# A change to a kernel

A Trainium2 kernel in raw Bass. Each change is traced through the code before it is run; then its result is given, and at the end why.

## The inputs

The reference program's inputs, by name, type and shape:

~~~text
L0_attn_a_x: float32 [4, 1024, 128]
L0_attn_a_wq: float32 [128, 128]
L0_attn_a_aq: float32 [16, 128]
L0_attn_a_bq: float32 [128, 16]
L0_attn_a_wk: float32 [128, 128]
L0_attn_a_ak: float32 [16, 128]
L0_attn_a_bk: float32 [128, 16]
L0_attn_a_wv: float32 [128, 128]
L0_attn_a_av: float32 [16, 128]
L0_attn_a_bv: float32 [128, 16]
L0_attn_a_wo: float32 [128, 128]
L0_attn_a_ao: float32 [16, 128]
L0_attn_a_bo: float32 [128, 16]
L0_attn_b_Wq: float32 [128, 128]
L0_attn_b_bq: float32 [128]
L0_attn_b_Wkd: float32 [128, 64]
L0_attn_b_bkd: float32 [64]
L0_attn_b_Wku: float32 [32, 256]
L0_attn_b_bku: float32 [256]
L0_attn_b_Wo: float32 [128, 128]
L0_attn_b_bo: float32 [128]
L0_ffn_router_w: float32 [8, 128]
L0_ffn_w1: float32 [8, 512, 128]
L0_ffn_w2: float32 [8, 128, 512]
~~~

## The kernel

This version passes the check below. Parts that the changes do not touch are left out, as marked.

~~~python
from contextlib import ExitStack
import concourse.bass as bass
from concourse import mybir
ALU = mybir.AluOpType
ACT = mybir.ActivationFunctionType
AX = mybir.AxisListType
F32 = mybir.dt.float32
BF16 = mybir.dt.bfloat16
U32 = mybir.dt.uint32
I32 = mybir.dt.int32
P = 128
D = 128
B = 4
S = 1024
NT = B * S
TILES = NT // P
H = 16
HD = D // H
EPS = 1e-5
NEG = -1e30
HG = 4
ROWG = 2
SLOTS = HG // ROWG
GROUPS = B * (H // HG)
QB = S // P
CH = 512
PARTS = 3
VW = 32
LARGE = [(0, 2), (1, 1), (2, 0), (0, 1), (1, 0), (0, 0)]
SMALL = [(1, 2), (2, 1), (2, 2)]
LROWS = len(LARGE) * HD
SROWS = len(SMALL) * HD
MROW = SROWS
AROWS = LROWS
E_N = 8
FF = 512
FC = FF // P
PAIRS = 2 * TILES
STEP = 8
UNROLL = 8
XTILES = -(-((PAIRS * P + E_N * (P - 1)) // P) // UNROLL) * UNROLL
UNITS = [(0, 0), (0, 3), (0, 2), (0, 1),
         (1, 0), (1, 1), (1, 2), (1, 3), (1, 7), (1, 6), (1, 5), (1, 4)]
NU = len(UNITS)
NDIAG = sum(j >= 4 * c for c, j in UNITS)
LAST = {c: max(u for u, (cc, _) in enumerate(UNITS) if cc == c) for c in (0, 1)}
LOW_KEYS_LAST = UNITS.index((1, 3))
PBUF = 4
LAG = 2
def unit_cols(u):
    c, j = UNITS[u]
    q0 = max(P * j, CH * c)
    return q0, CH * (c + 1) - q0
WAYS = 6
BY_DIAGONAL, BY_PAST = 3, 4
POSITIONS = (0, 2, 1, 3)
def max_steps():
    steps = []
    for half in range(2):
# ... lines 60 to 63 left out
        steps += [("diagonal", half, None, s) for s in range(SLOTS)]
    return steps
STEPS = max_steps()
BANKS = ROWG * len(STEPS)
LOW_STEPS = sum(half == 0 for _, half, _, _ in STEPS)
# ... lines 69 to 122 stand in the diff
class Norm:
    def __init__(self, nc, ctx, tag, x, xn, xnT, ident):
        sb = lambda n, s: ctx.enter_context(nc.sbuf_tensor(f"{tag}_{n}", s, F32))
        sem = lambda n: ctx.enter_context(nc.semaphore(f"{tag}_{n}"))
        self.nc, self.x, self.xn, self.xnT, self.ident = nc, x, xn, xnT, ident
        self.stats = sb("stats", [P, TILES, 6])
        self.mv = sb("mv", [P, TILES, 2])
        self.rstd = sb("rstd", [P, TILES])
        self.v, self.w = sb("v", [P, 4]), sb("w", [P, 4])
        self.bits = ctx.enter_context(nc.sbuf_tensor(f"{tag}_bits", [P, 4], I32))
        self.bank = [ctx.enter_context(nc.psum_tensor(f"{tag}_xT{i}", [P, CH], F32)) for i in range(2)]
        self.steps, self.xn_ready, self.xn_pool = sem("norm_steps"), sem("xn_ready"), sem("xn_pool")
        self.turned, self.copied = sem("turned"), sem("copied")
        self.sems = [self.steps, self.xn_ready, self.xn_pool, self.turned, self.copied]
    def normalise(self, dve, c, between=lambda i: None):
# ... lines 138 to 153 left out
        for i in range(NEWTON):
# ... lines 155 to 157 left out
            nc.vector.tensor_tensor(w, y, y, ALU.mult).then_inc(self.steps, 1)
            between(3 * i + 3)
            dve.wait_ge(self.steps, done + 1)
            nc.vector.scalar_tensor_tensor(out=w, in0=w, scalar=-0.5, in1=v, op0=ALU.mult,
                                           op1=ALU.mult).then_inc(self.steps, 1)
# ... lines 163 to 169 left out
    def scale(self, engine, c, tiles, done):
        for t in (4 * c + i for i in tiles):
            engine.tensor_scalar(self.xn[:, t, :], self.x[:, t, :], self.mv[:, t, 0:1], self.rstd[:, t:t + 1],
                                 ALU.subtract, ALU.mult).then_inc(done, 1)
# ... lines 174 to 179 left out
    def turn(self, pe, c):
        nc = self.nc
        self.wait_xn(pe, c + 1)
        if c >= 2:
            pe.wait_ge(self.copied, c - 1)
        for i in range(4):
            last = nc.tensor.transpose(self.bank[c % 2][:, i * P:(i + 1) * P], self.xn[:, 4 * c + i, :], self.ident[:])
        last.then_inc(self.turned, 1)
    def copy(self, act, c):
        act.wait_ge(self.turned, c + 1)
        self.nc.scalar.activation(self.xnT[:, c * CH:(c + 1) * CH], self.bank[c % 2][:], ACT.Copy).then_inc(self.copied, 1)
class Adder:
    def __init__(self, nc, ctx, tag, x, gate, y_dram, buffers):
        self.buffers = buffers
        sem = lambda n: ctx.enter_context(nc.semaphore(f"{tag}_{n}"))
        self.nc, self.x, self.gate, self.y_dram = nc, x, gate, y_dram
        self.y = [ctx.enter_context(nc.sbuf_tensor(f"{tag}_y{i}", [P, 2, 4, D], F32)) for i in range(self.buffers)]
        self.loaded = [sem(f"y_loaded{i}") for i in range(self.buffers)]
        self.scaled, self.first_added, self.added = sem("scaled"), sem("first_added"), sem("added")
        self.sems = [*self.loaded, self.scaled, self.first_added, self.added]
# ... lines 200 to 206 left out
    def scale(self, act, c):
        act.wait_ge(self.loaded[c % self.buffers], 32 * (c // self.buffers + 1))
        y = self.y[c % self.buffers]
        for i in range(4):
            self.nc.scalar.activation(y[:, 0, i, :], y[:, 0, i, :], ACT.Copy,
                                      scale=self.gate[:, 0, 4 * c + i:4 * c + i + 1]).then_inc(self.scaled, 1)
# ... lines 213 to 225 left out
    for row, parts in enumerate(products):
# ... lines 227 to 244 left out
def project(nc, tag, x, xn, xnT, ident, x_in, results, v_sb, k, loaded, wq, wk,
            wv, bq, bk, bv, latent, spent):
    N = NT // CH
    with ExitStack() as ctx:
        sb = lambda n, s, d: ctx.enter_context(nc.sbuf_tensor(f"{tag}_{n}", s, d))
        sem = lambda n: ctx.enter_context(nc.semaphore(f"{tag}_{n}"))
        ps = lambda n: [ctx.enter_context(nc.psum_tensor(f"{tag}_{n}{i}", [P, CH], F32)) for i in range(2)]
        qk_bank, v_bank, l_bank = ps("qk"), ps("v"), ps("l")
        parts = [sb(f"parts{i}", [P, PARTS, CH], BF16) for i in range(4)]
        rest = [sb(f"rest{i}", [P, CH], F32) for i in range(2)]
        gl = [sb(f"gl{i}", [64, CH], F32) for i in range(2)] if latent else None
        norm = Norm(nc, ctx, tag, x, xn, xnT, ident)
# ... lines 257 to 259 left out
        stored = [[sem(f"stored{s}_{i}") for i in range(2)] for s in range(2)]
# ... lines 261 to 387 left out
        def _(sp):
            for c in range(adder.buffers if adder else 0):
                adder.load(sp, c)
            for c in range(N):
                if c == 4:
                    for s in range(2):
                        for i in range(2):
                            sp.wait_ge(stored[s][i], 16 * STORES[s])
# ... lines 396 to 399 left out
                seq, half = divmod(c, S // CH)
                cols = slice(half * CH, (half + 1) * CH)
                for s, names in enumerate((("qL", "qS"), ("kL", "kS"))):
                    sp.wait_ge(third_done, 2 * c + s + 1)
                    for name, runs in zip(names, PLACES[s]):
                        for row, slot, n in runs:
                            sp.dma_start(k[name + "_dram"][seq, :, row:row + n, cols],
                                         parts[(2 * c + s) % 4][:, slot:slot + n, :]).then_inc(stored[s][c % 2], 16)
# ... lines 408 to 414 stand in the diff
    with ExitStack() as ctx:
        sb = lambda n, s, d: ctx.enter_context(nc.sbuf_tensor(f"{tag}_{n}", s, d))
        ps = lambda n, s: ctx.enter_context(nc.psum_tensor(f"{tag}_{n}", s, F32))
        sem = lambda n: ctx.enter_context(nc.semaphore(f"{tag}_{n}"))
        qL, qS, kL, kS, v = k["qL"], k["qS"], k["kL"], k["kS"], k["v"]
        prob = [sb(f"prob{i}", [P, HG, CH], F32) for i in range(PBUF)]
        ways = [sb(f"ways{i}", [P, ROWG, SLOTS, 4, WAYS], F32) for i in range(2)]
        mx = [sb(f"mx{i}", [P, ROWG, SLOTS * 4], F32) for i in range(2)]
        cut = [sb(f"cut{i}", [P, ROWG, PARTS, SLOTS * 4], BF16) for i in range(2)]
# ... lines 424 to 432 stand in the diff
        lo_loaded, hi_loaded = loaded
        v_set = sem("v_set")
        ring_ready, ring_free = sem("ring_ready"), sem("ring_free")
# ... lines 436 to 442 stand in the diff
            with eng.Fori(0, GROUPS // 2 - 1) as i:
                body(2 * i + 1, i, 1, False, False)
                body(2 * i + 2, i + 1, 0, False, False)
            body(GROUPS - 1, GROUPS // 2 - 1, 1, False, True)
        @block.sync
        def _(sp):
            def send(par, half):
                n = PARTS * SLOTS * 4
                for r in range(ROWG):
                    dst = qS[par][64 * r + MROW:64 * r + MROW + PARTS, half, :, :]
                    sp.dma_start(dst.rearrange("a s (i q) -> a (s i) q", q=P),
                                 mrow[half][n * r:n * (r + 1), :]).then_inc(m_loaded, 16)
            def load(g, par, half):
                load_group(nc, sp, k, loaded, g, par, half)
            load(1, 1, 0)
            load(1, 1, 1)
            sp.wait_ge(st_free, 1)
# ... lines 460 to 487 stand in the diff
        @block.gpsimd
        def _(pool):
# ... lines 490 to 496 stand in the diff
            def cut_max(n, half):
                parts = cut[half]
                pool.wait_ge(joined, n + 1)
                nc.gpsimd.tensor_tensor(parts[:, :, 0, :], mx[half][:], zero[:], ALU.add).then_inc(chain, 1)
                pool.wait_ge(chain, 3 * n + 1)
                nc.gpsimd.tensor_tensor(rest[:], mx[half][:], parts[:, :, 0, :], ALU.subtract).then_inc(chain, 1)
                pool.wait_ge(chain, 3 * n + 2)
                nc.gpsimd.tensor_tensor(parts[:, :, 1, :], rest[:], zero[:], ALU.add).then_inc(chain, 1)
                pool.wait_ge(chain, 3 * n + 3)
                nc.gpsimd.tensor_tensor(parts[:, :, 2, :], rest[:], parts[:, :, 1, :], ALU.subtract).then_inc(cut_done, 1)
            fill = pool.alloc_register(f"{tag}_fill")
            pool.reg_mov(fill, 0)
            nc.gpsimd.memset(zero[:], 0.0)
            values(0, 0)
# ... lines 511 to 517 stand in the diff
                            pool.wait_ge(pv_done, NU * g)
                        values(g + 1, 1 - par)
                    for what, x, y in ORDER[u]:
# ... lines 521 to 527 stand in the diff
                                                pattern=[[0, HG], [1, P]], channel_multiplier=-1
                                                ).then_inc(sel_done, 1)
# ... lines 530 to 552 stand in the diff
                        act.wait_ge(pv_done, NU * g + u - PBUF + 1)
                    for what, x, y in ORDER[u]:
                        if skipped((what, x, y), first, last):
                            continue
                        bank = (odd + at) % 2
                        if what == "scores":
                            act.wait_ge(st_ready, base + at + 1)
                            nc.scalar.activation(prob[u % PBUF][:, ROWG * x:ROWG * (x + 1), 0:n], st[bank][:, :, 0:n],
# ... lines 561 to 574 stand in the diff
            def maxima(par, step, at, bank):
                what, half, i, s = STEPS[step]
                q, kk, first = qL[par], kL[par], half * CH
                rows = [slice(64 * r, 64 * r + LROWS) for r in range(ROWG)]
                all64 = [slice(64 * r, 64 * r + 64) for r in range(ROWG)]
# ... lines 580 to 624 left out
            def st_wait(at):
                if not (isinstance(at, int) and at < 2):
                    pe.wait_ge(st_free, at - 1)
            def turn_max(n, half, at, bank):
                st_wait(at)
# ... lines 630 to 641 stand in the diff
                keys, queries = slice(j * P, (j + 1) * P), slice(q0 - c * CH, q0 - c * CH + n)
                st_wait(at)
                for r in range(ROWG):
                    rows = slice(64 * r, 64 * r + LROWS)
                    nc.tensor.matmul(st[bank][:, r, 0:n], kL[par][rows, s, keys], qL[par][rows, c, s, queries],
                                     start=True, stop=False, skip_group_check=True)
                for r in range(ROWG):
                    rows = slice(64 * r, 64 * r + AROWS)
                    last = nc.tensor.matmul(st[bank][:, r, 0:n], kS[par][rows, s, keys], qS[par][rows, c, s, queries],
                                            start=False, stop=True, skip_group_check=True)
                last.then_inc(st_ready, 1)
            def product(g, par, w, back, first, last):
                c, j = UNITS[w]
                q0, n = unit_cols(w)
                off = q0 - c * CH
                if w == 0:
                    pe.wait_ge(v_set, g + 1)
                if w in (0, LAST[0] + 1) and not (first and w == 0):
                    pe.wait_ge(o_copied, 2 * g + (w > 0))
# ... lines 661 to 670 stand in the diff
                                            skip_group_check=True)
                made.then_inc(pv_done, 1)
            pe.wait_ge(lo_loaded[0], NL)
            pe.wait_ge(hi_loaded[0], NL)
            for step in range(len(STEPS)):
                maxima(0, step, ROWG * step, ROWG * step % RING)
# ... lines 677 to 683 stand in the diff
                        if not last:
                            pe.wait_ge(lo_loaded[1 - par], NL * (nth + par + 1))
                    if u == LAST[0] + 1:
                        pe.wait_ge(m_loaded, NM * (2 * g + 2))
                    for what, x, y in ORDER[u]:
                        if skipped((what, x, y), first, last):
                            continue
                        bank = (odd + at) % 2
                        if what == "scores":
                            scores(par, u, x, base + at, bank)
                        elif what == "maxima":
                            if x == LOW_STEPS:
                                pe.wait_ge(hi_loaded[1 - par], NL * (nth + par + 1))
                            maxima(1 - par, x, BANKS * (g + 1) + ROWG * x, ROWG * x % RING)
                        elif what == "product":
                            back = u < LAG
                            if not (first and back):
# ... lines 701 to 713 stand in the diff
            def row_max(n, at, bank):
                what, half, i, s = STEPS[n // ROWG]
                r = n % ROWG
                dve.wait_ge(ring_ready, at + 1)
                to = ways[half]
                if what == "past":
                    dst, src = to[:, r, s, POSITIONS.index(i), BY_PAST:BY_PAST + 1], ring[bank][:]
                elif what == "across":
                    dst, src = to[:, r, :, POSITIONS.index(2), 0], ring[bank][:].rearrange("p (s k) -> p s k", s=SLOTS)
                else:
                    src = ring[bank][:].rearrange("p (t k) -> p t k", t=4)
                    if what == "diagonal":
                        dst = to[:, r, s, :, BY_DIAGONAL]
                    else:
                        last = POSITIONS.index(1) * WAYS + WAYS - 1
                        dst = to[:, r, s, :, :].rearrange("p i w -> p (i w)")[:, last:last + 4]
                nc.vector.tensor_reduce(dst, src, AX.X, ALU.max).then_inc(ring_free, 1)
            def join_max(half, seen):
                dve.wait_ge(ring_free, seen)
# ... lines 733 to 747 stand in the diff
            for n in range(BANKS):
                row_max(n, n, n % RING)
                if n == LOW_BANKS - 1:
# ... lines 751 to 814 stand in the diff
                    for i in range(4):
                        t = 4 * m + i
                        last = nc.tensor.matmul(logit_bank[m % 2][:, i, :], xnT[:, t * P:(t + 1) * P], router,
                                                start=True, stop=True)
# ... lines 819 to 839 stand in the diff
                if bo is not None and n < N:
                    for t in range(4 * n, 4 * n + 4):
# ... lines 842 to 847 stand in the diff
                if i == 0:
                    dve.wait_ge(logits_made, c + 1)
                    nc.vector.tensor_copy(logits[:, 4 * c:4 * c + 4, :], logit_bank[c % 2][:]).then_inc(logits_got, 1)
                elif i < 5:
                    t = 4 * c + i - 1
                    dve.wait_ge(logits_got, c + 1)
                    nc.vector.max(top[:, t, :], logits[:, t, :]).then_inc(tops, 1)
                elif i < 9:
                    t = 4 * c + i - 5
                    dve.wait_ge(tops, t + 1)
                    nc.vector.max_index(at[:, t, :], top[:, t, :], logits[:, t, :]).then_inc(at_done, 1)
            for n in range(N + LAGGING):
                if n < N:
                    dve.wait_ge(made, n + 1)
                    if bo is not None:
                        dve.wait_ge(biased, 4 * n + 4)
                    xs = x[:, 4 * n:4 * n + 4, :]
                    nc.vector.tensor_tensor(xs, o_bank[n % 2][:].rearrange("p (i d) -> p i d", d=D), xs,
                                            ALU.add).then_inc(added, 1)
                    dve.wait_ge(added, n + 1)
                    norm.normalise(dve, n, (lambda i: top_of(n - LAGGING, i)) if n >= LAGGING else (lambda i: None))
# ... lines 869 to 876 stand in the diff
                             xn[:, c * QB:(c + 1) * QB, :]).then_inc(xn_out, 16)
            sp.wait_ge(xn_out, 16 * B)
def route(nc, tag, top, at, k, gate, take, give, tile_expert):
    with ExitStack() as ctx:
        sb = lambda n, s, d=F32: ctx.enter_context(nc.sbuf_tensor(f"{tag}_{n}", s, d))
        ps = lambda n, s: ctx.enter_context(nc.psum_tensor(f"{tag}_{n}", s, F32))
        sem = lambda n: ctx.enter_context(nc.semaphore(f"{tag}_{n}"))
        before = ps("before", [P, E_N, PAIRS])
        total = ps("total", [P, E_N, PAIRS])
        inverse_parts = ps("inverse", [P, 2, XTILES])
# ... lines 887 to 894 left out
        ntile, end, shift = sb("ntile", [P, E_N]), sb("end", [P, E_N]), sb("shift", [P, E_N])
# ... lines 896 to 905 left out
        inverse = sb("inverse_sum", [P, XTILES])
        spare, pair0, wrap = sb("spare", [P, XTILES]), sb("pair0", [P, XTILES]), sb("wrap", [P, XTILES])
        exp_done, small = sem("exp_done"), sem("small")
        hot_done, counted = sem("hot_done"), sem("counted")
        placed = sem("placed")
        rows_hot, tiles_hot, mixed = sem("rows_hot"), sem("tiles_hot"), sem("mixed")
        token_id = sem("token_id")
        tile_id = [sem("tile_id_pool"), sem("tile_id_dve")]
# ... lines 914 to 1034 left out
    N = XTILES // UNROLL
    G0, P0 = 2 * N * turn_no, N * turn_no
    with ExitStack() as ctx:
        sb = lambda n, s, d=F32: ctx.enter_context(nc.sbuf_tensor(f"{tag}_{n}", s, d))
        sem = lambda n: ctx.enter_context(nc.semaphore(f"{tag}_{n}"))
        ps = lambda n: [ctx.enter_context(nc.psum_tensor(f"{tag}_{n}{i}", [P, CH], F32)) for i in range(2)]
        t_bank, h_bank, y_bank = ps("t"), ps("h"), ps("y")
# ... lines 1042 to 1048 left out
        indexed, turned, xT_ready, w_ready = sem("indexed"), sem("turned"), sem("xT_ready"), sem("w_ready")
# ... lines 1050 to 1098 left out
            def turn(j, r):
                t = UNROLL * j + r
                if not (isinstance(j, int) and t < 2):
                    pe.wait_ge(xT_ready, t - 1)
                pe.wait_ge(gathered[r % XB], 16 * (2 * j + r // XB + 1 + G0))
                nc.tensor.transpose(t_bank[r % 2][:, 0:P], xg[r % XB][:], ident[:]).then_inc(turned, 1)
# ... lines 1105 to 1178 left out
    N = TILES // 4
# ... lines 1180 to 1205 left out
def hybrid_block(nc, a, out):
    with ExitStack() as ctx:
        sb = lambda n, s, d=F32: ctx.enter_context(nc.sbuf_tensor(n, s, d))
        x = sb("x", [P, TILES, D])
        xn = sb("xn", [P, TILES, D])
        xnT = sb("xnT", [P, NT])
        ident = sb("ident", [P, P])
# ... lines 1213 to 1224 left out
        top, at = sb("top", [P, TILES, 8]), sb("at", [P, TILES, 8], U32)
# ... lines 1226 to 1230 left out
        router = sb("router", [P, E_N])
        wA = {n: sb(f"wA_{n}", [P, D]) for n in "qkvo"}
        lora_a = {n: sb(f"lora_a_{n}", [16, D]) for n in "qkvo"}
        lora_b = {n: sb(f"lora_b_{n}", [16, D]) for n in "qkvo"}
        b_wq, b_wo = sb("b_wq", [P, D]), sb("b_wo", [P, D])
        b_wkd, b_wku = sb("b_wkd", [P, 64]), sb("b_wku", [64, 2 * D])
        b_bq, b_bk, b_bkd = sb("b_bq", [P, 1]), sb("b_bk", [P, 1]), sb("b_bkd", [64, 1])
# ... lines 1238 to 1244 stand in the diff
        xn_dram = nc.dram_tensor("xn_rows", (NT, D), F32).ap()
        y_dram = nc.dram_tensor("expert_rows", (2 * NT + XTILES * P, D), F32).ap()
        x_in = [ctx.enter_context(nc.semaphore(f"x_in{c}")) for c in range(B)]
        loaded = [[[ctx.enter_context(nc.semaphore(f"loaded_{layer}{half}{par}")) for par in range(2)]
                   for half in range(2)] for layer in "ab"]
        later_in = ctx.enter_context(nc.semaphore("later_in"))
        bias = a["bku"]
        later = [(router[:], a["router"]), (b_wq[:], a["b_wq"]), (b_wo[:], a["b_wo"]),
                 (b_wkd[:], a["b_wkd"]), (b_wku[0:32, :], a["b_wku"]), (b_wku[32:64, :], a["b_wku"]),
                 (b_bq[:], a["bq"].unsqueeze(1)), (b_bk[:], bias[0:D].unsqueeze(1)),
                 (b_bkd[:], a["bkd"].unsqueeze(1)), (b_bv[:], bias[D:2 * D].partition_broadcast(P)),
                 (b_bo[:], a["bo"].partition_broadcast(P)), (w1[:], a["w1"]), (w2[:], a["w2"])]
        gathered = [ctx.enter_context(nc.semaphore(f"gathered{i}")) for i in range(4)]
        put = [ctx.enter_context(nc.semaphore(f"put{i}")) for i in range(UNROLL)]
        consts = {"ident": ident, "ident_bf": ident_bf, "mask": mask, "pick": pick, "earlier": earlier, "all_ones": all_ones,
# ... lines 1260 to 1265 stand in the diff
            w_in, c0, folded, lora_done = sem("w_in"), sem("c0"), sem("folded"), sem("lora_done")
            c1, padded = sem("c1"), sem("padded")
            spent = [w_in, c0, c1, padded, folded, lora_done]
            bank = c2.enter_context(nc.psum_tensor("fold", [P, 4, D], F32))
            block = c2.enter_context(nc.Block())
# ... lines 1271 to 1276 left out
            def _(act):
                for m in "qkvo":
                    for dst, src in ((wA[m], a["wT_" + m]), (lora_a[m], a["la_" + m]), (lora_b[m], a["lb_" + m])):
                        act.dma_start(dst[:], src).then_inc(w_in, 16)
            @block.gpsimd
            def _(pool):
# ... lines 1283 to 1303 left out
                nc.gpsimd.affine_select(out=pick[:, 0, 0:64], in_=pick[:, 0, 0:64], compare_op=ALU.not_equal, fill=1.0,
                                        base=0, pattern=[[-1, 64]], channel_multiplier=1).then_inc(c0, 1)
                pool.wait_ge(c0, 5)
                nc.gpsimd.affine_select(out=pick[:, 0, 0:64], in_=pick[:, 0, 0:64], compare_op=ALU.not_equal, fill=1.0,
                                        base=-64, pattern=[[-1, 64]], channel_multiplier=1).then_inc(c0, 1)
# ... lines 1309 to 1312 left out
                nc.gpsimd.tensor_copy(ident_bf[:], ident[:]).then_inc(c0, 1)
                nc.gpsimd.tensor_copy(count_up_bf[:], count_up[:]).then_inc(c0, 1)
                nc.gpsimd.tensor_copy(count_steps[:], count_up[:].unsqueeze(2).broadcast_to([P, P, STEP])).then_inc(c0, 1)
                for i in range(2):
                    nc.gpsimd.memset(v[i][:, :, :, HD:HD + 1], 1.0).then_inc(padded, 1)
                    nc.gpsimd.memset(v[i][:, :, :, HD + 1:VW], 0.0).then_inc(padded, 1)
# ... lines 1319 to 1325 left out
            def _(dve):
                for i in range(2):
                    nc.vector.memset(qS[i][:], 0.0).then_inc(padded, 1)
                    nc.vector.memset(kS[i][:], -1.0).then_inc(padded, 1)
                dve.wait_ge(lora_done, 1)
                for n, m in enumerate("qkvo"):
                    nc.vector.scalar_tensor_tensor(out=wA[m][:], in0=bank[:, n, :], scalar=1.0 / 16, in1=wA[m][:],
                                                   op0=ALU.mult, op1=ALU.add).then_inc(folded, 1)
# ... lines 1334 to 1348 stand in the diff
def kernel(**inputs):
    import numpy as np
    import concourse.bacc as bacc
    from concourse.bass_utils import run_bass_kernel_spmd
    def get(n):
# ... lines 1354 to 1361 left out
    arrays.update(
        w1=w1.transpose(2, 0, 1),
        w2=w2.reshape(w2.shape[0], w2.shape[1], 4, 128).transpose(3, 0, 2, 1),
        router=get("L0_ffn_router_w").T,
# ... lines 1366 to 1378 left out
~~~

## The check

Each version is built for the chip and then run in the instruction-level simulator with its race detector on. The run must end, and the outputs must be finite and agree with the reference within bounds. A version can fail by a data race, a semaphore race, a deadlock, NaN or inf, wrong values, a read of memory that it has not written, or a refusal by the build. The simulator fills memory that was never written with NaN and refuses most reads of bytes that still belong to an earlier tile.

## Change 1, to the kernel above

~~~diff
--- before.py
+++ after.py
@@ -69,54 +69,57 @@
 LOW_BANKS = ROWG * LOW_STEPS
 RING = 3
 assert BANKS % RING == 0
+BODY = (
+    "scores maxima scores product maxima",
+    "scores turn1 maxima product copy scores maxima",
+    "scores product maxima scores",
+    "scores maxima scores product",
+    "scores maxima scores product maxima",
+    "scores scores maxima product copy turn0 maxima",
+    "scores maxima scores product maxima",
+    "scores scores maxima product",
+    "scores maxima product scores",
+    "scores maxima product scores maxima",
+    "scores product scores maxima",
+    "scores scores maxima product",
+)
 def plan():
-    made = []
-    for u in range(NU):
-        w = (u - LAG) % NU
-        n, m = unit_cols(u)[1], unit_cols(w)[1]
-        first, product, second = ("scores", 0, 0), ("product", w, 0), ("scores", 1, 0)
-        items = [first, second, product]
-        for item in items:
-            made.append((u, item, n if item[0] == "scores" else 2 * m + 160))
-    total = sum(cost for *_, cost in made)
-    order, step, at = [[] for _ in range(NU)], 0, 0
-    for u, item, cost in made:
-        order[u].append(item)
-        if (u, item) == (1, ("scores", 0, 0)):
-            order[u].append(("turn", 1, 0))
-        at += cost
-        while step < len(STEPS) and at >= (step + 0.5) * 0.96 * total / len(STEPS) - cost / 2:
-            order[u].append(("maxima", step, 0))
-            step += 1
-            if at < (step + 0.5) * 0.96 * total / len(STEPS):
-                break
-    assert step == len(STEPS)
+    order, step = [], 0
+    for u, body in enumerate(BODY):
+        items, pair, w = [], 0, (u - LAG) % NU
+        for what in body.split():
+            if what == "scores":
+                items.append((what, pair, 0))
+                pair += 1
+            elif what == "maxima":
+                items.append((what, step, 0))
+                step += 1
+            elif what == "product":
+                items.append((what, w, 0))
+            elif what == "copy":
+                items.append((what, UNITS[w][0], int(u < LAG)))
+            else:
+                items.append(("turn", 1, 0) if what == "turn1" else ("turn", 0, 1))
+        order.append(items)
     order[0].append(("parts", 1, 0))
-    order[5].append(("parts", 0, 1))
-    order[6].append(("turn", 0, 1))
-    for c, back in ((1, 1), (0, 0)):
-        u = (LAST[c] + LAG) % NU
-        order[u].insert(1 + order[u].index(("product", LAST[c], 0)), ("copy", c, back))
-        order[u + 1].append(("out", c, back))
-        order[u + 2].append(("norm", c, back))
+    order[4].append(("parts", 0, 1))
     return order
 ORDER = plan()
-USES = ("scores", "turn", "out")
+assert sum(what == "maxima" for items in ORDER for what, *_ in items) == len(STEPS)
+USES = ("scores", "turn")
 def skipped(item, first, last):
     what, x, y = item
-    return (first and what in ("copy", "out", "norm") and y == 1) or (
+    return (first and what == "copy" and y == 1) or (
         last and (what == "maxima" or (what in ("parts", "turn") and y == 1)))
-def uses(first, last):
+def uses(last):
     return [(what, x if what != "scores" else (u, x)) for u, items in enumerate(ORDER) for what, x, y in items
-            if what in USES and not skipped((what, x, y), first, last)]
-PER_GROUP = len(uses(False, False))
-assert PER_GROUP % 2 == 0 and len(uses(True, False)) == PER_GROUP - 1
-def use_base(g, first):
-    return 1 if first else PER_GROUP * g
-def use_at(what, x, first, last):
-    return uses(first, last).index((what, x))
-def use_bank(what, x, first, last):
-    return (use_base(0, first) + use_at(what, x, first, last)) % 2
+            if what in USES and not skipped((what, x, y), False, last)]
+PER_GROUP = len(uses(False))
+assert PER_GROUP % 2 == 0
+def use_base(g):
+    return 1 + PER_GROUP * g
+def use_at(what, x, last):
+    return uses(last).index((what, x))
 NEWTON = 3
 POOL_TILES = 1
 NORM_STEPS = 11 + 3 * NEWTON
@@ -408,7 +411,41 @@
             for s in range(2):
                 for i in range(2):
                     sp.wait_ge(stored[s][i], 16 * STORES[s] * (N // 2))
-def attention(nc, tag, v_sb, ctx_sb, k, loaded, later, later_in, spent):
+class Results:
+    def __init__(self, nc, ctx, tag, k):
+        sem = lambda n: ctx.enter_context(nc.semaphore(f"{tag}_{n}"))
+        self.nc, self.o_dram, self.r_dram = nc, k["o_dram"], k["r_dram"]
+        self.cT, self.spread, self.sums, self.inverse = k["cT"], k["spread"], k["sums"], k["inverse"]
+        self.o_copied, self.stored, self.inverted = sem("o_copied"), sem("o_stored"), sem("inverted")
+        self.sums_in, self.inverse_out, self.rows_in = sem("sums_in"), sem("inverse_out"), sem("rows_in")
+        self.scaled = sem("o_scaled")
+    def store(self, sp, oT, g, c):
+        sp.wait_ge(self.o_copied, 2 * g + c + 1)
+        dst = bass.AP(self.o_dram.tensor, g * (P * S) + c * CH, [[S, P], [1, CH]])
+        sp.dma_start(dst, oT[:]).then_inc(self.stored, 16)
+    def fetch_sums(self, sp, b):
+        sp.wait_ge(self.stored, 16 * 2 * (H // HG) * (b + 1))
+        src = bass.AP(self.o_dram.tensor, (b * H * VW + HD) * S, [[VW * S, H], [P, S // P], [1, P]])
+        sp.dma_start(self.sums[:, b, :], src).then_inc(self.sums_in, 16)
+    def invert(self, dve, b):
+        dve.wait_ge(self.sums_in, 16 * (b + 1))
+        self.nc.vector.reciprocal(self.inverse[:, b, :], self.sums[:, b, :]).then_inc(self.inverted, 1)
+    def put_inverse(self, sp, b):
+        sp.wait_ge(self.inverted, b + 1)
+        sp.dma_start(bass.AP(self.r_dram.tensor, b * H * S, [[P, P], [1, P]]), self.inverse[:, b, :]
+                     ).then_inc(self.inverse_out, 16)
+    def fetch_rows(self, sp, b):
+        cols = slice(b * S, (b + 1) * S)
+        sp.dma_start(self.cT[:, cols], bass.AP(self.o_dram.tensor, b * H * VW * S,
+                                               [[VW * S, H], [S, HD], [1, S]])).then_inc(self.rows_in, 16)
+        sp.wait_ge(self.inverse_out, 16 * (b + 1))
+        sp.dma_start(self.spread[:, cols], bass.AP(self.r_dram.tensor, b * H * S, [[S, H], [0, HD], [1, S]])
+                     ).then_inc(self.rows_in, 16)
+    def scale(self, eng, engine, n):
+        eng.wait_ge(self.rows_in, 32 * (n // 2 + 1))
+        cols = slice(n * CH, (n + 1) * CH)
+        engine.tensor_tensor(self.cT[:, cols], self.cT[:, cols], self.spread[:, cols], ALU.mult).then_inc(self.scaled, 1)
+def attention(nc, tag, v_sb, results, k, loaded, later, later_in, spent):
     SCALE = float(HD) ** -0.5
     MPARTS = ROWG * PARTS * SLOTS * 4
     NM = ROWG * 16
@@ -424,9 +461,7 @@
         zero = sb("zero", [P, ROWG, SLOTS * 4], F32)
         rest = sb("rest", [P, ROWG, SLOTS * 4], F32)
         mrow = [sb(f"mrow{i}", [MPARTS, P], BF16) for i in range(2)]
-        oT = sb("oT", [P, CH], F32)
-        turned_o = [sb(f"turned_o{i}", [P, 4, HG, VW], F32) for i in range(2)]
-        rec = [sb(f"rec{i}", [P, 4, HG], F32) for i in range(2)]
+        oT = [sb(f"oT{i}", [P, CH], F32) for i in range(2)]
         st = [ps(f"st{i}", [P, ROWG, CH]) for i in range(2)]
         ring = [ps(f"ring{i}", [P, CH]) for i in range(RING)]
         pv = ps("pv", [P, CH])
@@ -436,7 +471,7 @@
         joined, chain, cut_done = sem("joined"), sem("chain"), sem("cut_done")
         ways_set, m_loaded = sem("ways_set"), sem("m_loaded")
         st_ready, st_free, sel_done, pv_done = sem("st_ready"), sem("st_free"), sem("sel_done"), sem("pv_done")
-        o_copied, rec_done, normed = sem("o_copied"), sem("rec_done"), sem("normed")
+        o_copied = results.o_copied
         block = ctx.enter_context(nc.Block())
         def groups(eng, body):
             body(0, 0, 0, True, False)
@@ -460,28 +495,37 @@
             send(0, 0)
             for dst, src in later:
                 sp.dma_start(dst, src).then_inc(later_in, 16)
-            def step(g, par, first, last):
-                base = use_base(g, first)
-                sp.wait_ge(st_free, base + use_at("turn", 1, first, last) + 1)
+            def step(g, par, first, last, half_done=lambda: None):
+                sp.wait_ge(st_free, use_base(g) + use_at("turn", 1, last) + 1)
                 send(par, 1)
-                if last:
-                    return
-                sp.wait_ge(st_free, base + use_at("turn", 0, first, last) + 1)
-                send(1 - par, 0)
+                if not first:
+                    results.store(sp, oT[1], g - 1, 1)
+                half_done()
+                results.store(sp, oT[0], g, 0)
+                if not last:
+                    sp.wait_ge(st_free, use_base(g) + use_at("turn", 0, last) + 1)
+                    send(1 - par, 0)
             def step_and_load(g, par, first):
                 step(g, par, first, False)
-                base = use_base(g, first)
-                sp.wait_ge(st_ready, base + use_at("scores", (LOW_KEYS_LAST, SLOTS - 1), first, False) + 1)
+                sp.wait_ge(st_ready, use_base(g) + use_at("scores", (LOW_KEYS_LAST, SLOTS - 1), False) + 1)
                 load(g + 2, par, 0)
-                sp.wait_ge(st_ready, base + use_at("scores", (NU - 1, SLOTS - 1), first, False) + 1)
+                sp.wait_ge(st_ready, use_base(g) + use_at("scores", (NU - 1, SLOTS - 1), False) + 1)
                 load(g + 2, par, 1)
+            def sums():
+                for b in range(B - 1):
+                    results.fetch_sums(sp, b)
             step_and_load(0, 0, True)
             with sp.Fori(0, GROUPS // 2 - 2) as i:
                 step_and_load(2 * i + 1, 1, False)
                 step_and_load(2 * i + 2, 0, False)
             step_and_load(GROUPS - 3, 1, False)
             step(GROUPS - 2, 0, False, False)
-            step(GROUPS - 1, 1, False, True)
+            step(GROUPS - 1, 1, False, True, sums)
+            for b in range(B - 1):
+                results.put_inverse(sp, b)
+            for b in range(B - 1):
+                results.fetch_rows(sp, b)
+            results.store(sp, oT[1], GROUPS - 1, 1)
             sp.wait_ge(m_loaded, 2 * GROUPS * NM)
             if later:
                 sp.wait_ge(later_in, 16 * len(later))
@@ -490,7 +534,7 @@
             for s in spent:
                 nc.gpsimd.sem_clear(s)
             spent[:] = [v_set, ring_ready, ring_free, joined, chain, cut_done, ways_set, m_loaded, st_ready, st_free,
-                        sel_done, pv_done, o_copied, rec_done, normed]
+                        sel_done, pv_done]
             def values(g, par):
                 nc.gpsimd.tensor_copy(v[par][:, :, :, 0:HD],
                                       v_sb[:, g, :, :].rearrange("p t (h d) -> p t h d", d=HD)).then_inc(v_set, 1)
@@ -511,7 +555,7 @@
             pool.wait_ge(v_set, 1)
             cut_max(0, 0)
             def body(g, nth, par, first, last):
-                base = use_base(g, first)
+                base = use_base(g)
                 for u, (c, j) in enumerate(UNITS):
                     if u == 6 and not last:
                         if not first:
@@ -521,7 +565,7 @@
                         if what == "parts" and not skipped((what, x, y), first, last):
                             cut_max(2 * (g + y) + x, x)
                     if j >= 4 * c:
-                        pool.wait_ge(st_free, base + use_at("scores", (u, SLOTS - 1), first, last) + 1)
+                        pool.wait_ge(st_free, base + use_at("scores", (u, SLOTS - 1), last) + 1)
                         pool.reg_mul(fill, fill, 2)
                         diag = prob[u % PBUF][:, :, 0:P]
                         nc.gpsimd.affine_select(out=diag, in_=diag, compare_op=ALU.is_ge, fill=fill, base=0,
@@ -530,23 +574,19 @@
             groups(pool, body)
         @block.scalar
         def _(act):
-            def copy_out(g, c):
+            def copy_out(g, c, first):
                 act.wait_ge(pv_done, NU * g + LAST[c] + 1)
-                nc.scalar.activation(oT[:], pv[:], ACT.Copy).then_inc(o_copied, 1)
+                if not first:
+                    act.wait_ge(results.stored, 16 * (2 * g + (1 if c else -1)))
+                nc.scalar.activation(oT[c][:], pv[:], ACT.Copy).then_inc(o_copied, 1)
             def copy_max(n, half, at, bank):
                 act.wait_ge(st_ready, at + 1)
                 if not (isinstance(n, int) and n < 2):
                     act.wait_ge(m_loaded, NM * (n - 1))
                 nc.scalar.activation(mrow[half][:], st[bank][0:MPARTS, 0, 0:P], ACT.Copy).then_inc(st_free, 1)
-            def copy_turned(g, c, at, bank, early):
-                act.wait_ge(st_ready, at + 1)
-                if not early:
-                    act.wait_ge(normed, 2 * g + c - 1)
-                nc.scalar.activation(turned_o[c][:].rearrange("p i h w -> p (i h w)"), st[bank][:, 0, :],
-                                     ACT.Copy).then_inc(st_free, 1)
             copy_max(0, 0, 0, 0)
             def body(g, nth, par, first, last):
-                base, at, odd = use_base(g, first), 0, use_base(0, first) % 2
+                base, at, odd = use_base(g), 0, use_base(0) % 2
                 for u in range(NU):
                     _, n = unit_cols(u)
                     if not (first and u < PBUF):
@@ -561,14 +601,11 @@
                                                  ACT.Exp, scale=SCALE).then_inc(st_free, 1)
                         elif what == "turn":
                             copy_max(2 * (g + y) + x, x, base + at, bank)
-                        elif what == "out":
-                            copy_turned(g - y, x, base + at, bank, first)
                         elif what == "copy":
-                            copy_out(g - y, x)
+                            copy_out(g - y, x, first and x == 0)
                         at += what in USES
                 if last:
-                    copy_out(g, 1)
-                    copy_turned(g, 1, base + at, (odd + at) % 2, False)
+                    copy_out(g, 1, False)
             groups(act, body)
         @block.tensor
         def _(pe):
@@ -630,12 +667,6 @@
                 pe.wait_ge(cut_done, n + 1)
                 nc.tensor.matmul(st[bank][0:MPARTS, 0, 0:P], cut[half][:].rearrange("p r a x -> p (r a x)"),
                                  k["ident_bf"][:], start=True, stop=True).then_inc(st_ready, 1)
-            def turn_out(g, c, at, bank):
-                st_wait(at)
-                pe.wait_ge(o_copied, 2 * g + c + 1)
-                for i in range(4):
-                    last = nc.tensor.transpose(st[bank][:, 0, i * P:(i + 1) * P], oT[:, i * P:(i + 1) * P], k["ident"][:])
-                last.then_inc(st_ready, 1)
             def scores(par, u, s, at, bank):
                 c, j = UNITS[u]
                 q0, n = unit_cols(u)
@@ -661,10 +692,8 @@
                 if j >= 4 * c:
                     d = sum(jj >= 4 * cc for cc, jj in UNITS[:w + 1])
                     pe.wait_ge(sel_done, NDIAG * g + d)
-                elif back:
-                    pe.wait_ge(st_free, use_base(g, False) + use_at("scores", (w, SLOTS - 1), False, False) + 1)
                 else:
-                    pe.wait_ge(st_free, use_base(g, first) + use_at("scores", (w, SLOTS - 1), first, last) + 1)
+                    pe.wait_ge(st_free, use_base(g) + use_at("scores", (w, SLOTS - 1), last and not back) + 1)
                 for h in range(HG):
                     made = nc.tensor.matmul(pv[VW * h:VW * (h + 1), off:off + n], v[par][:, j, h, :],
                                             prob[w % PBUF][:, h, 0:n], start=(j == 0), stop=True,
@@ -677,7 +706,7 @@
                 if step == LOW_STEPS + 3:
                     turn_max(0, 0, 0, 0)
             def body(g, nth, par, first, last):
-                base, at, odd = use_base(g, first), 0, use_base(0, first) % 2
+                base, at, odd = use_base(g), 0, use_base(0) % 2
                 for u, (c, j) in enumerate(UNITS):
                     if u == 0:
                         pe.wait_ge(m_loaded, NM * (2 * g + 1))
@@ -701,13 +730,10 @@
                                 product(g - back, (1 - par) if back else par, x, back, first, last)
                         elif what == "turn":
                             turn_max(2 * (g + y) + x, x, base + at, bank)
-                        elif what == "out":
-                            turn_out(g - y, x, base + at, bank)
                         at += what in USES
                 if last:
                     for w in range(NU - LAG, NU):
                         product(g, par, w, False, first, last)
-                    turn_out(g, 1, base + at, (odd + at) % 2)
             groups(pe, body)
         @block.vector
         def _(dve):
@@ -733,15 +759,6 @@
                 out = mx[half][:].rearrange("p r (s b a) -> p (r s) a b", s=SLOTS, a=2)
                 partial = ways[half][:].rearrange("p r s (a b) w -> p (r s) a b w", a=2)
                 nc.vector.tensor_reduce(out, partial, AX.X, ALU.max).then_inc(joined, 1)
-            def norm_out(g, c, at):
-                dve.wait_ge(st_free, at + 1)
-                o = turned_o[c]
-                nc.vector.reciprocal(rec[c][:], o[:, :, :, HD]).then_inc(rec_done, 1)
-                dve.wait_ge(rec_done, 2 * g + c + 1)
-                dst = ctx_sb[:, g, 4 * c:4 * c + 4, :]
-                nc.vector.tensor_tensor(dst.rearrange("p i (h d) -> p i h d", d=HD), o[:, :, :, 0:HD],
-                                        rec[c][:].unsqueeze(3).broadcast_to([P, 4, HG, HD]),
-                                        ALU.mult).then_inc(normed, 1)
             for half in range(2):
                 nc.vector.memset(ways[half][:], -3e38).then_inc(ways_set, 1)
             dve.wait_ge(ways_set, 2)
@@ -751,64 +768,51 @@
                     join_max(0, LOW_BANKS)
             join_max(1, BANKS)
             def body(g, nth, par, first, last):
-                base = use_base(g, first)
                 for u in range(NU):
                     for what, x, y in ORDER[u]:
-                        if skipped((what, x, y), first, last):
-                            continue
-                        if what == "maxima":
+                        if what == "maxima" and not last:
                             for n in range(ROWG * x, ROWG * (x + 1)):
                                 row_max(n, BANKS * (g + 1) + n, n % RING)
                                 if n == LOW_BANKS - 1:
                                     join_max(0, BANKS * (g + 1) + LOW_BANKS)
                                 elif n == BANKS - 1:
                                     join_max(1, BANKS * (g + 2))
-                        elif what == "norm":
-                            norm_out(g - y, x, base + use_at("out", x, first, last))
                 if last:
-                    norm_out(g, 1, base + len(uses(first, last)))
+                    for b in range(B - 1):
+                        results.invert(dve, b)
+                    for n in range(2 * (B - 1)):
+                        results.scale(dve, nc.vector, n)
             groups(dve, body)
-def close_attention(nc, tag, ctx_sb, x, xn, xnT, xn_dram, wo, bo, router, top, at, ident):
+def close_attention(nc, tag, results, x, xn, xnT, xn_dram, wo, bo, router, top, at, ident):
     N = TILES // 4
     with ExitStack() as ctx:
         sem = lambda n: ctx.enter_context(nc.semaphore(f"{tag}_{n}"))
         ps = lambda n: [ctx.enter_context(nc.psum_tensor(f"{tag}_{n}{i}", [P, CH], F32)) for i in range(2)]
-        t_bank, o_bank = ps("t"), ps("o")
-        cT = [ctx.enter_context(nc.sbuf_tensor(f"{tag}_cT{i}", [P, CH], F32)) for i in range(2)]
-        rows = [ctx.enter_context(nc.sbuf_tensor(f"{tag}_rows{i}", [P, 4, D], F32)) for i in range(2)]
+        o_bank = ps("o")
         logit_bank = [ctx.enter_context(nc.psum_tensor(f"{tag}_logits{i}", [P, 4, E_N], F32)) for i in range(2)]
         logits = ctx.enter_context(nc.sbuf_tensor(f"{tag}_logits", [P, TILES, E_N], F32))
         norm = Norm(nc, ctx, tag, x, xn, xnT, ident)
-        gathered = sem("gathered")
-        turned, copied, made, added, biased = sem("ctx_turned"), sem("ctx_copied"), sem("made"), sem("added"), sem("biased")
+        made, added, biased = sem("made"), sem("added"), sem("biased")
         logits_made, logits_got, tops, at_done, xn_out = (sem("logits_made"), sem("logits_got"), sem("tops"),
                                                           sem("at_done"), sem("xn_out"))
         block = ctx.enter_context(nc.Block())
         LAGGING = 2
         @block.tensor
         def _(pe):
-            for n in range(N + 3):
+            for n in range(N + 2):
                 if n < N:
-                    pe.wait_ge(gathered, n + 1)
+                    pe.wait_ge(results.scaled, n + 1)
                     if n >= 2:
-                        pe.wait_ge(copied, n - 1)
+                        pe.wait_ge(added, n - 1)
                     for i in range(4):
-                        last = nc.tensor.transpose(t_bank[n % 2][:, i * P:(i + 1) * P], rows[n % 2][:, i, :],
-                                                   ident[:])
-                    last.then_inc(turned, 1)
-                if 0 <= n - 1 < N:
-                    m = n - 1
-                    pe.wait_ge(copied, m + 1)
-                    if m >= 2:
-                        pe.wait_ge(added, m - 1)
-                    for i in range(4):
-                        last = nc.tensor.matmul(o_bank[m % 2][:, i * P:(i + 1) * P], cT[m % 2][:, i * P:(i + 1) * P],
+                        t = 4 * n + i
+                        last = nc.tensor.matmul(o_bank[n % 2][:, i * P:(i + 1) * P], results.cT[:, t * P:(t + 1) * P],
                                                 wo, start=True, stop=True)
                     last.then_inc(made, 1)
+                if 0 <= n - 1 < N:
+                    norm.turn(pe, n - 1)
                 if 0 <= n - 2 < N:
-                    norm.turn(pe, n - 2)
-                if 0 <= n - 3 < N:
-                    m = n - 3
+                    m = n - 2
                     pe.wait_ge(norm.copied, m + 1)
                     if m >= 2:
                         pe.wait_ge(logits_got, m - 1)
@@ -819,21 +823,8 @@
                     last.then_inc(logits_made, 1)
         @block.scalar
         def _(act):
-            for n in range(N + 2):
-                if n < N:
-                    if n >= 2:
-                        act.wait_ge(turned, n - 1)
-                    seq, half = divmod(n, S // CH)
-                    groups = ctx_sb[:, seq * (H // HG):(seq + 1) * (H // HG), 4 * half:4 * half + 4, :]
-                    nc.scalar.activation(rows[n % 2][:].rearrange("p k (g w) -> p k g w", w=HG * HD),
-                                         groups.rearrange("p g k w -> p k g w"), ACT.Copy).then_inc(gathered, 1)
-                if 0 <= n - 2 < N:
-                    norm.copy(act, n - 2)
-                if n < N:
-                    act.wait_ge(turned, n + 1)
-                    if n >= 2:
-                        act.wait_ge(made, n - 1)
-                    nc.scalar.activation(cT[n % 2][:], t_bank[n % 2][:], ACT.Copy).then_inc(copied, 1)
+            for n in range(N):
+                norm.copy(act, n)
         @block.gpsimd
         def _(pool):
             for n in range(N + 1):
@@ -842,6 +833,9 @@
                         nc.gpsimd.tensor_tensor(x[:, t, :], x[:, t, :], bo[:], ALU.add).then_inc(biased, 1)
                 if n >= 1:
                     norm.help(pool, n - 1)
+                if n == 3:
+                    for last in (N - 2, N - 1):
+                        results.scale(pool, nc.gpsimd, last)
         @block.vector
         def _(dve):
             def top_of(c, i):
@@ -869,8 +863,13 @@
                 else:
                     for i in range(9):
                         top_of(n - LAGGING, i)
+                if n == 1:
+                    results.invert(dve, B - 1)
         @block.sync
         def _(sp):
+            results.fetch_sums(sp, B - 1)
+            results.put_inverse(sp, B - 1)
+            results.fetch_rows(sp, B - 1)
             for c in range(B):
                 norm.wait_xn(sp, 2 * (c + 1))
                 sp.dma_start(xn_dram[c * S:(c + 1) * S, :].rearrange("(t p) d -> p t d", p=P),
@@ -1238,7 +1237,9 @@
         b_bv, b_bo = sb("b_bv", [P, D]), sb("b_bo", [P, D])
         large = {n: nc.dram_tensor(f"{n}_parts", (B, D, len(LARGE), S), BF16).ap() for n in ("qL", "kL")}
         small = {n: nc.dram_tensor(f"{n}_parts", (B, D, len(SMALL), S), BF16).ap() for n in ("qS", "kS")}
-        by_group = xnT[:].rearrange("p (g t w) -> p g t w", g=GROUPS, t=QB)
+        o_dram = nc.dram_tensor("attention_rows", (GROUPS, P, S), F32).ap()
+        r_dram = nc.dram_tensor("attention_sums", (B, H, S), F32).ap()
+        sums, inverse = sb("sums", [P, B, P]), sb("inverse", [P, B, P])
         qL, qS = ([sb(f"{n}{i}", [P, 2, SLOTS, CH], BF16) for i in range(2)] for n in ("qL", "qS"))
         kL, kS = ([sb(f"{n}{i}", [P, SLOTS, S], BF16) for i in range(2)] for n in ("kL", "kS"))
         v = [sb(f"v{i}", [P, QB, HG, VW]) for i in range(2)]
@@ -1260,6 +1261,9 @@
                   "count_up": count_up, "by_tile": by_tile, "count_up_bf": count_up_bf,
                   "count_steps": count_steps, "token_no": token_no, "spare_row": spare_row,
                   "ones_row": ones_row, "qL": qL, "qS": qS, "kL": kL, "kS": kS, "v": v}
+        consts.update(o_dram=o_dram, r_dram=r_dram, sums=sums, inverse=inverse, cT=xnT[:],
+                      spread=xn[:].rearrange("p t d -> p (t d)"))
+        results = [Results(nc, ctx, layer, consts) for layer in "ab"]
         consts.update({n + "_dram": d for n, d in (*large.items(), *small.items())})
         with ExitStack() as c2:
             sem = lambda n: c2.enter_context(nc.semaphore(n))
@@ -1334,15 +1338,15 @@
         with nc.sbuf_tensor("v_sb", [P, GROUPS, QB, HG * HD], F32) as v_sb:
             project(nc, "pa", x, xn, xnT, ident, x_in, None, v_sb, consts, loaded[0],
                     wA["q"][:], wA["k"][:], wA["v"][:], None, None, None, None, spent)
-            attention(nc, "aa", v_sb, by_group, consts, loaded[0], later, later_in, spent)
-        close_attention(nc, "oa", by_group, x, xn, xnT, xn_dram, wA["o"][:], None, router[:], top, at, ident)
+            attention(nc, "aa", v_sb, results[0], consts, loaded[0], later, later_in, spent)
+        close_attention(nc, "oa", results[0], x, xn, xnT, xn_dram, wA["o"][:], None, router[:], top, at, ident)
         route(nc, "ra", top, at, consts, gate, take, give, tile_expert)
         experts(nc, "ea", xn_dram, y_dram, take, give, tile_expert, w1, w2, ident, gathered, put, 0)
         with nc.sbuf_tensor("v_sb2", [P, GROUPS, QB, HG * HD], F32) as v_sb:
             project(nc, "pb", x, xn, xnT, ident, None, (gate, y_dram), v_sb, consts, loaded[1],
                     b_wq[:], b_wku[:, 0:D], b_wku[:, D:2 * D], b_bq[:, 0:1], b_bk[:, 0:1], b_bv, {"wkd": b_wkd, "bkd": b_bkd}, spent)
-            attention(nc, "ab", v_sb, by_group, consts, loaded[1], [], later_in, spent)
-        close_attention(nc, "ob", by_group, x, xn, xnT, xn_dram, b_wo[:], b_bo, router[:], top, at, ident)
+            attention(nc, "ab", v_sb, results[1], consts, loaded[1], [], later_in, spent)
+        close_attention(nc, "ob", results[1], x, xn, xnT, xn_dram, b_wo[:], b_bo, router[:], top, at, ident)
         route(nc, "rb", top, at, consts, gate, take, give, tile_expert)
         experts(nc, "eb", xn_dram, y_dram, take, give, tile_expert, w1, w2, ident, gathered, put, 1)
         close(nc, x, gate, y_dram, out)
~~~

### Trace

1. The hunks in order.
 - The plan: `BODY` replaces computed costs. `out` and `norm` go, `USES` is scores and turn, and `use_base(g)` is `1 + PER_GROUP * g`.
 - New `Results`: `o_dram`, `r_dram`, `sums`, `inverse`, `cT` and `spread`, with semaphores `o_copied`, `stored`, `inverted`, `sums_in`, `inverse_out`, `rows_in`, `scaled`.
 - Attention: `oT` becomes two buffers and `turned_o`/`rec` go. SP stores rows, fetches sums, puts inverses and fetches rows. DVE inverts and scales chunks 0 to 5.
 - Close: the transposes and row copies go. PE multiplies from `results.cT`, Pool scales chunks 6 and 7, and SP fetches the last batch.
 - Top level: two DRAM tensors, `sums`, `inverse`, and two `Results` whose `cT` is `xnT` and `spread` is `xn`.

2. The plan's counts. `maxima` per unit is 2,2,1,1,2,2,2,1,1,2,1,1 = 18, and an assert ties this to `len(STEPS)`. Uses are 24 scores plus 2 turns = 26, even, so `PER_GROUP` passes its assert. The first use of a group is 1, 27, 53, always bank 1, after `turn_max(0, 0, 0, 0)` on bank 0. In the last group only `turn 0` of the next group is dropped from `uses(True)`, and the consumers drop it too. Bank parity agrees on ACT and PE.

3. Does the accumulator `pv` drain in order? The product at u=5 is w=3=`LAST[0]`, followed by `copy` with c=0, y=0. At u=1 it is w=11=`LAST[1]`, then `copy` with c=1, y=1. PE's w=0 and w=4 products wait for `o_copied` 2g and 2g+1. The copies precede those products in the plan, and no wait looks backwards. The last group issues w=10 and 11, then `copy_out(g, 1, False)`. No cycle appears.

4. Can two stores share `stored` unsafely? Store (g,0) is number 2g+1 and (g,1) is number 2g+2. `copy_out(g,1)` waits for 16*(2g+1), which is every store issued by then: store (g,1) cannot be issued before this copy raises `o_copied`. `copy_out(g,0)` waits for 16*(2g-1), which `copy_out(g-1,1)` had already met with nothing later issued. For g=1, c=0 the value is 16; for g=15, c=1 it is 496 with 31 stores issued. The semaphore is exact, and both `oT` buffers are free before they are rewritten.

5. SP's order in the last step. Store (14,1) is number 30 and needs `o_copied` 30, hence a copy that waited for `stored` 464. `sums()` then waits for 128, 256 and 384, all already passed. Store (15,0) follows, which lets `copy_out(15,1)` reach 496. Store (15,1) comes after the row fetches. No deadlock, since DVE's `invert` waits only for SP's fetches.

6. Addresses. Batch b starts at `b*H*VW*S` = b*524288, equal to group 4b at `4b*P*S`. The sum row is row 8 of each 32. The fetch gives 16*8 = 128 rows of 128 into `sums[:, b, :]`. The put is contiguous, partition h*8+k at h*1024+k*128. `spread` reads it with step 0 over 8 partitions, and `cT` takes rows h*8+d. The values line up, and every byte read has been written.

7. Does the last store's `oT[1]` lose its memory? It may still be in flight when attention's stack closes. The close phase's small tensors (`logits` is 1 KiB a partition) follow a freed `v_sb` of 64 KiB a partition, below `oT` if allocation is a stack. The data side is covered by `fetch_sums(3)` waiting for 512 = 16*32. This does not look like the fault.

8. Does `sums_in` identify its DMA? In `sums()`, SP issues `fetch_sums` for b=0, 1, 2, each `.then_inc(self.sums_in, 16)`. The `stored` values are already past, so nothing stops SP between them. DVE runs `dve.wait_ge(self.sums_in, 16 * (b + 1))`. For b=0 it needs 16 while 48 are on the way: ten increments of fetch 0 and six of fetch 1 satisfy it. The Trainium skill's DMA page says that two DMAs in flight on one semaphore can pass `wait sem >= 16*(k+1)` before DMA k has landed, and that completion is not FIFO per issuing engine. SP makes no wait on `sums_in`, so no line orders them. `reciprocal` may read unlanded columns.

9. The same question for `inverse_out`. DVE raises `inverted` and SP issues three puts, each adding 16. `fetch_rows(0)` then waits for 16 with puts 1 and 2 possibly in flight. The wait can again be met by mixed increments.

10. And `rows_in`. `fetch_rows(0)` issues two DMAs, then `fetch_rows(1)` issues its own with only an `inverse_out` wait between. DVE's `scale` n=0 waits for 32 out of an eventual 96; increments from batch 1 or 2 can supply part of them. n=2 waits for 64 the same way. Only the final 96 is exact. In close, 128 is the total of eight DMAs, so Pool's waits are sound.

11. Does the passing code share semaphores in this manner? It keeps `x_in` per batch, `loaded` per half and parity, `stored[s][c % 2]` per parity, `gathered` and `put` per slot, and waits for totals on `later_in` and `m_loaded`. Those are arrangements in which no second DMA is in flight at an intermediate wait. The new three semaphores leave that discipline.

12. The close phase. PE waits for `scaled` n+1, raised by DVE six times and then by Pool twice, in different blocks, so ordered. `norm.copy` overwrites `xnT` chunk n after `turned`, which follows `xn_ready`, `added` and `made` for that chunk. `spread` chunk n is read before `normalise` writes those `xn` tiles. Pool's n=3 scales need DVE's `invert(B - 1)` after n=1, and DVE gets there using chunks 0 and 1, already scaled. No cycle. `o_bank` reuse waits for `added` n-1.

13. Weighing. The plan, the addresses, the `stored` chain and the close phase hold. The first fault met is the `sums_in` wait of 16 with three fetches in flight, followed by `inverse_out` and `rows_in`. The waits are ambiguous on every schedule that leaves the DMAs overlapping, and no line prevents it. A stale read would be its consequence, but the wait itself is what a race detector would meet first. The forecast is a semaphore race; the remaining doubt is whether the detector treats one queue's DMAs as ordered.

Verdict before the run: it fails with a semaphore race (chance of passing: 20 in 100).

### Result

The version failed with a semaphore race.

~~~text
SemaphoreRace: DVE (I-4156) waits for semaphore $128 a_sums_in >= 16, which can be met by SP (I-1258) (incremented it to 16) and also by SP (I-1262) (incremented it to 48): on hardware the wait may pass after either.
~~~

## Trying a fix

Steps 8, 9 and 10 found it. DVE's `a_sums_in >= 16` wait is `invert` with b=0; SP's I-1258 and I-1262, reaching 16 and 48, match the first and third `fetch_sums`. Each wait needs the total issued in its phase; `inverse_out` and `rows_in` need the same, and this spends no more semaphores.

~~~diff
--- before.py
+++ after.py
@@ -429,5 +429,5 @@
         sp.dma_start(self.sums[:, b, :], src).then_inc(self.sums_in, 16)
     def invert(self, dve, b):
-        dve.wait_ge(self.sums_in, 16 * (b + 1))
+        dve.wait_ge(self.sums_in, 16 * max(b + 1, B - 1))
         self.nc.vector.reciprocal(self.inverse[:, b, :], self.sums[:, b, :]).then_inc(self.inverted, 1)
     def put_inverse(self, sp, b):
@@ -439,9 +439,9 @@
         sp.dma_start(self.cT[:, cols], bass.AP(self.o_dram.tensor, b * H * VW * S,
                                                [[VW * S, H], [S, HD], [1, S]])).then_inc(self.rows_in, 16)
-        sp.wait_ge(self.inverse_out, 16 * (b + 1))
+        sp.wait_ge(self.inverse_out, 16 * max(b + 1, B - 1))
         sp.dma_start(self.spread[:, cols], bass.AP(self.r_dram.tensor, b * H * S, [[S, H], [0, HD], [1, S]])
                      ).then_inc(self.rows_in, 16)
     def scale(self, eng, engine, n):
-        eng.wait_ge(self.rows_in, 32 * (n // 2 + 1))
+        eng.wait_ge(self.rows_in, 32 * max(n // 2 + 1, B - 1))
         cols = slice(n * CH, (n + 1) * CH)
         engine.tensor_tensor(self.cT[:, cols], self.cT[:, cols], self.spread[:, cols], ALU.mult).then_inc(self.scaled, 1)
~~~

In attention the waits become 48, 48 and 96, all that SP issues there; in close they become 64, 64 and 128. The last batch's increments follow the earlier waits. SP issues all three fetches before it needs `inverted`, so no cycle forms. Memory and semaphore counts stay the same. The remaining risk is a fault hidden behind this one, such as the last `oT[1]` store still in flight at the phase boundary, or the `stored` waits in `sums()`. Chance of passing: 77 in 100.

The patched version passed the check.

The run confirms that waits for 48, 48 and 96, then 64, 64 and 128, clear the check; the patched version was not run on a chip. The patch cures the fault, but gives up overlap: batch 0's `invert`, `spread` fetch and `scale` now wait for batches 1 and 2. Semaphores per batch would keep it, at the price of more semaphores (not run). No run tested the `inverse_out` or `rows_in` hunk alone. The forecast's two suspects, the last `oT[1]` store and the `stored` waits, raised nothing.

## Why change 1 failed

The deciding rule is in the message and in the Trainium skill's DMA page: a DMA's engines finish independently, so a wait below the total in flight can be filled by a later DMA. Before the change `norm_out` normalised from SBUF, ordered by `st_free` and `rec_done`, with no DMA on that path. By that page a chip would be exposed too: `reciprocal` could read `sums[:, 0, :]` before batch 0 has fully landed (not run).

The trace in hindsight. The forecast was right. Step 8 decided it. Step 7 is false at "a freed `v_sb` of 64 KiB a partition": 16 × 8 × 32 × 4 bytes is 16 KiB. Its placement of the freed memory was a guess.

Step 11 is false at "waits for totals on `later_in` and `m_loaded`": PE also waits on `m_loaded` at the intermediate `NM * (2 * g + 1)`, which is safe because the next send needs a turn that PE issues only after that wait. Its sentence that no second DMA is in flight at an intermediate wait is false for `stored` in `project`: at `c == 4` SP waits for `16 * STORES[s]`, one chunk's stores, after it has issued those of two chunks on each parity. That is safe if the later chunk's stores are issued only after the earlier chunk's have landed, as the reuse of `parts` requires; the lines that would order them are left out. The lists `gathered` and `put` are printed, but the DMAs that raise them are in left-out lines.

Steps 9 and 10 found two more shared semaphores; the failing run stopped before reporting either. The patched version still shares all three, but its waits on them ask for totals. The pass clears the `stored` chain, the plan and the close phase for the simulator only.

To carry over. When a change issues several DMAs on one semaphore, look at each DMA that a wait on it does not count. It is safe if it is issued only after that wait, or only after the DMAs that the wait counts have landed. If neither holds, and the waiting engine does not already know from an earlier wait that the counted DMAs have landed, the wait must ask for the full total, or the DMAs need separate semaphores: an intermediate multiple of 16 then identifies no particular DMA, even when one engine issued them all.
